# A change to a kernel

A Trainium2 kernel in raw Bass. Each change is traced through the code before it is run; then its result is given, and at the end why.

## The inputs

The reference program's inputs, by name, type and shape:

~~~text
x: float32 [100000, 64]
src: int32 [25000]
dst: int32 [25000]
edge_attr_3: float32 [25000, 3]
edge_weight: float32 [25000]
L0_gnn_w_proj: float32 [4, 64, 64]
L0_gnn_radial_score: float32 [4, 64]
L0_gnn_tangential_score: float32 [4, 64]
L0_gnn_radial_distance_scale: float32 []
L0_gnn_w_out: float32 [64, 64]
L1_gnn_nb_W: float32 [3, 64, 64]
L1_gnn_nb_b: float32 [3, 64]
L1_gnn_self_W: float32 [3, 64, 64]
L1_gnn_self_b: float32 [3, 64]
L1_gnn_att1_W: float32 [3, 128, 64]
L1_gnn_att1_b: float32 [3, 64]
L1_gnn_att2_W: float32 [3, 64, 1]
L1_gnn_att2_b: float32 [3, 1]
~~~

## The kernel

This version passes the check below. Parts that the changes do not touch are left out, as marked.

~~~python
from contextlib import ExitStack
import numpy as np
import concourse.bass as bass
from concourse import mybir
F32 = mybir.dt.float32
BF16 = mybir.dt.bfloat16
I32 = mybir.dt.int32
ALU = mybir.AluOpType
ACT = mybir.ActivationFunctionType
AX = mybir.AxisListType
ds = bass.ds
P = 128
N, F = 100000, 64
E = 25000
HEADS, LAYERS = 4, 3
H8 = 2 * HEADS
GAMMA, ZETA = -0.45, 1.05
LN_EPS = 1e-5
TE = 126
CARRY = TE
T = 200
HT = T // 2
SLOTS = T * TE
C = 4
NCH = T // C
RING = 5
DEEP = 24
ROWF = 2 * F + 1
GRP = 5
NG = T // GRP
EP_ = 125
PAIRS_IN = 2 * 16 * T // RING
ROWS_IN = PAIRS_IN + 16 * T // RING
SORT = 32768
SW = SORT // P
HALF = N // 2
OFFSET = 1 << 23
FLIP = -2147483648 + 32767
NOWHERE = 2.0e6
FAR = 1.0e6
T1 = 196
SL1 = T1 * P
RB1 = SL1 // 256
NC1 = T1 // C
USE_DST, USE_PUT, USE_POS = 0, 1, 2
LOW = -1.0e38
HUGE = 3.4028234663852886e38
HC = 8
KC = T // HC
SCAN = KC * TE
RW = 8
DCH = 96
DB = NCH
DA = DCH - DB
TAILP = (N - P * RW * DCH) // (2 * RW)
assert P * RW * DCH + 2 * RW * TAILP == N
def build(nc, a, out):
    ctx = ExitStack()
    with ctx:
        def sb(name, shape, dt=F32):
            return ctx.enter_context(nc.sbuf_tensor(name, shape, dt))
        def sem(name):
            return ctx.enter_context(nc.semaphore(name))
        def dram(name, shape, dt=F32):
            return nc.dram_tensor(name, shape, dt, kind="Internal").ap()
        def at(ap, offset, pattern):
            return bass.AP(tensor=ap.tensor, offset=offset, ap=pattern)
        key_d = dram("keys", (2, SORT))
        e_d = dram("edge_rows", (E, ROWF))
        dstf_d = dram("dst_float", (E, 1))
        NTROW = 128 + T * 128 + 128
        node_d = dram("tile_nodes", (2, NTROW))
        flag_d = dram("tile_flags", (2, 2, T))
# ... lines 74 to 84 left out
        S = regs[:, :].bitcast(BF16).rearrange("p (t e) -> p t e", e=P)
# ... lines 86 to 91 left out
        KA, KB = b1[:, 0:512], b1[:, 512:1024]
        NI = b1[:, 1024:1536].bitcast(I32)
        NF = b1[:, 1536:2048]
        EI = b1[:, 2048:2560].bitcast(I32)
        T1t, T2t = b1[:, 2560:3072], b1[:, 3072:3584]
        SG = b1[:, 4352:4368]
        PI = b1[:, 4368:4369].bitcast(I32)
        PB = b1[:, 4369:4376].bitcast(I32)
        TR = b1[0:HT, 4400:4400 + 512].bitcast(I32)
# ... lines 101 to 105 left out
        ND = ndf[:, 0:254].rearrange("r (q j) -> r q j", j=127)
# ... lines 107 to 109 left out
        NE = b1[0:HT, 9080:9080 + 252].rearrange("r (q j) -> r q j", j=126)
        NLt = b1[0:HT, 9600:9602]
        FUt = b1[0:HT, 9602:9604]
        NX = ndf[0:RB1, 254:512]
        NXr = b2[0:RB1, 2000:2258]
        EX, EXr = b2[0:RB1, 2300:2556], b2[0:RB1, 2600:2856]
        NP, EP = b2[0:RB1, 2900:3158], b2[0:RB1, 3200:3456]
        SC, SN = b2[0:RB1, 3500:3756], b2[0:RB1, 3800:4056]
        FULL = b2[0:RB1, 4060:4061]
        N48 = b2[0:RB1, 4061:4062]
        SMB = b2[0:RB1, 4100:4228].bitcast(BF16)
        PIX = [b2[0:RB1, 4300 + k * RB1:4300 + (k + 1) * RB1] for k in range(2)]
        PADT = b1[0:1, 9700:9828]
        INIT = b1[0:100, 10000:11000]
        node = [sb("node0", [P, T])]
        scat_i = [sb(f"scat_i{o}", [P, n_], I32) for o, n_ in enumerate((T, T1))]
        own_i = sb("own_i", [P, T1], I32)
        far_i = sb("far_i", [P, T1], I32)
# ... lines 128 to 131 left out
        G = sb("G", [P, 2, C, 2, F])
        XC = sb("XC", [P, 2, C, 2, F])
        SQ = sb("SQ", [P, 2, C, 2, F])
        VS = sb("VS", [P, 2, C, F])
        TS = sb("TS", [P, 2, C, F])
# ... lines 137 to 141 left out
        GR = regs[:, 0:DEEP * 8 * F].rearrange("p (r c d f) -> p r c d f", c=C, d=2, f=F)
        ROW = b2[:, 6000:6000 + 2 * C * ROWF].rearrange("p (b c f) -> p b c f", b=2, f=ROWF)
        DT = [regs[0:F + 1, k * GRP * P:(k + 1) * GRP * P] for k in range(2)]
        SE = sb("SE", [P, T, 2])
        Zs = [t_[:, :, :, :, :].rearrange("p b c d f -> p (b c d f)").rearrange("p (c h f) -> p c h f", c=C, f=F) for t_ in (G, XC)]
        ZTs = [SQ[:, :, :, :, :].rearrange("p b c d f -> p (b c d f)"), den[:, 1024:2048]]
        LGP = regs[:, 9480:9480 + T * H8]
        BT = den[:, 3200:4000].rearrange("p (t h) -> p t h", h=HEADS)
        NB = [den[:, k * 512:(k + 1) * 512].rearrange("p (t e) -> p t e", e=P) for k in range(2)]
        STg = [den[:, 2048 + k * 512:2560 + k * 512].rearrange("p (t e) -> p t e", e=P) for k in range(2)]
        IDS = den[0:64, 0:SCAN + 2]
        SQn = den[0:64, 0:SCAN]
        SAME = regs[0:64, 0:SCAN + 1]
        NEG = regs[0:64, 3160:3160 + SCAN + 1]
        SL = regs[0:64, 6320:6320 + SCAN]
        SP_ = regs[0:64, 9480:9480 + SCAN]
# ... lines 158 to 160 left out
        FLS = den[0:F, 4000:4400].rearrange("f (t k) -> f t k", k=2)
        AF, AB, BF_, BB = [den[0:F, k * 200:(k + 1) * 200] for k in range(4)]
        CF = den[0:F, 1024:1424].rearrange("f (k t) -> f k t", k=2)
        CT = den[0:HT, 1424:1680].rearrange("r (q f) -> r q f", f=F)
        FLB = [sb(f"FLB{o}", [F, 2, T]) for o in range(1)]
# ... lines 166 to 170 left out
        TAB = regs[:, 9500:9884].bitcast(BF16).rearrange("p (k j) -> p k j", k=3)
        four = lambda ap: ap.rearrange("p c d f -> p (c d) f")
        LR = [[regs[:, 6400 + b * 768 + n_ * 256:6656 + b * 768 + n_ * 256].rearrange("p (k f) -> p k f", f=F) for n_ in range(3)] for b in range(2)]
# ... lines 174 to 177 left out
        QI = [regs[:, 11880 + k * T1:11880 + (k + 1) * T1].bitcast(I32) for k in range(3)]
        far_r = regs[:, 12468:12468 + T1]
        ER = regs[0:RB1, 12670:12798].bitcast(BF16).rearrange("r (q j) -> r q j", q=2)
        FT = [den[:, b * 256:(b + 1) * 256] for b in range(2)]
        F12 = [den[:, 512 + b * 512:1024 + b * 512] for b in range(2)]
        HH = [den[:, 1536 + b * 256:1792 + b * 256] for b in range(2)]
        RB = [XC[:, b, 0:2].rearrange("p c d f -> p (c d f)").bitcast(BF16) for b in range(2)]
        OH = [SQ[:, b, 0:2].rearrange("p c d f -> p (c d f)").bitcast(BF16) for b in range(2)]
        PICK = [den[:, 1024 + k * 256:1280 + k * 256] for k in range(C)]
        Z = [den[:, 2048 + b * 256:2304 + b * 256].rearrange("p (k f) -> p k f", f=F) for b in range(2)]
        MR, PF, PB_, MT, DEGR = [den[0:RB1, 2560 + k * 256:2816 + k * 256] for k in range(5)]
        B1, B2, CARF, CARB = [den[0:1, 3840 + k * 100:3840 + k * 100 + RB1] for k in range(4)]
        X2 = den[0:1, 4240:4242]
        SUM = [G[:, b, 0:2].rearrange("p c d f -> p (c d) f") for b in range(2)]
# ... lines 192 to 198 left out
        farf = sb("farf", [P, T1])
        steps = sb("steps", [P, 256])
        row_of = sb("row_of", [P, 1])
        perm_i = [perm0, VAL1[:, :].bitcast(I32)]
        posv = VAL0[:, :]
        smr = sb("smr", [RB1, 257])
        SWAP = sb("SWAP", [P, P])
# ... lines 206 to 218 left out
        bank = [ctx.enter_context(nc.psum_tensor(f"bank{i}", [P, 512], F32)) for i in range(8)]
        s = {}
        def signal(name):
            if name not in s:
                s[name] = sem(name)
            return s[name]
# ... lines 225 to 239 left out
        def staged(n, stages):
            for i in range(n + max(lag for lag, _ in stages)):
                for lag, fn in stages:
                    if 0 <= i - lag < n:
                        fn(i - lag)
        def flat8(t_, b):
            return t_[:, b].rearrange("p c d f -> p (c d f)")
        def pair_major(t_):
            return t_[:, 0:T1].rearrange("p (c h q) -> p q h c", q=2, h=2)
        def by_pair(t_):
            return t_.rearrange("p (q h) f -> p q h f", h=2)
        def by_half(t_):
            return t_.rearrange("p (h q) f -> p q h f", h=2)
        def early(c):
            return isinstance(c, int) and c < 2
        def tiles(c, shift=0):
            return slice(c * C + shift, c * C + shift + C) if isinstance(c, int) else ds(c * C + shift, C)
        def one(c, k):
            return slice(c * C + k, c * C + k + 1) if isinstance(c, int) else ds(c * C + k, 1)
        def bc(ap, n):
            return ap.unsqueeze(len(ap.shape)).broadcast_to([*ap.shape, n])
        ctx.enter_context(nc.allow_non_contiguous_dma(reason="columns of flags, biases and ends of tiles"))
        block = ctx.enter_context(nc.Block())
        def dense_rows(ap, c):
            if isinstance(c, int):
                return ap[0:P * RW * DCH, :].rearrange("(p c r) f -> c p r f", c=DCH, r=RW)[c]
            return ap[0:P * RW * DCH, :].rearrange("(p c r) f -> c p r f", c=DCH, r=RW)[ds(c, 1)].rearrange("o p r f -> (o p) r f")
        def dense_tail(ap, u):
            return ap[P * RW * DCH:N, :].rearrange("(p u r) f -> u p r f", u=2, r=RW)[u]
        dBuf = list(zip(dX, dC, dQ))
        assert all(len(range(k, DA + 2, 3)) == (DA + 2) // 3 for k in range(3))
        RUN_A, RUN_B = ("da", 0, 0), ("da", DA + 2, (DA + 2) // 3)
        LOOP_A, LOOP_B = ("dl", 0, 0), ("dl", DB, DB // 2)
        def dense_stores(k):
            return len(range(k, DA + 2, 3))
        def dense_first(v, tag, c, k, n, j, buf):
            X_, C_, _ = buf[k]
            v.wait_ge(signal(f"{tag[0]}_in{k}"), (j + (tag[2] + 1)) * 16)
            v.tensor_reduce(dstat[0:n, k, 0], X_[0:n], AX.X, ALU.add)
            v.drain()
            v.scalar_tensor_tensor(C_[0:n], dstat[0:n, k, 0].unsqueeze(2).broadcast_to([n, RW, F]), -1.0 / F,
                                   X_[0:n], ALU.mult, ALU.add).then_inc(signal(f"{tag[0]}_cen"), 1)
        def dense_second(v, tag, c, k, n, buf):
            v.wait_ge(signal(f"{tag[0]}_sq"), c + (tag[1] + 1))
            v.tensor_reduce(dstat[0:n, k, 1], buf[k][2][0:n], AX.X, ALU.add).then_inc(signal(f"{tag[0]}_var"), 1)
        def dense_third(v, tag, c, k, n, buf):
            X_, C_, _ = buf[k]
            v.wait_ge(signal(f"{tag[0]}_std"), c + (tag[1] + 1))
            v.reciprocal(dstat[0:n, k, 2], dstat[0:n, k, 2])
            v.drain()
            v.scalar_tensor_tensor(C_[0:n], C_[0:n], 0.0,
                                   dstat[0:n, k, 2].unsqueeze(2).broadcast_to([n, RW, F]), ALU.max, ALU.mult)
            v.drain()
            v.tensor_tensor(X_[0:n], X_[0:n], C_[0:n], ALU.add).then_inc(signal(f"{tag[0]}_done"), 1)
        def dense_square(s_, tag, c, k, n, buf):
            s_.wait_ge(signal(f"{tag[0]}_cen"), c + (tag[1] + 1))
            s_.activation(buf[k][2][0:n], buf[k][1][0:n], ACT.Square).then_inc(signal(f"{tag[0]}_sq"), 1)
        def dense_root(s_, tag, c, k, n, buf):
            s_.wait_ge(signal(f"{tag[0]}_var"), c + (tag[1] + 1))
            s_.activation(dstat[0:n, k, 2], dstat[0:n, k, 1], ACT.Sqrt, bias=eps_c[0:n, :], scale=1.0 / F).then_inc(signal(f"{tag[0]}_std"), 1)
        def dense_sp(sp, tag, src, dst):
            t_ = tag
            def load(c, k, j):
                if j is not None:
                    sp.wait_ge(signal(f"{t_[0]}_out{k}"), (j + t_[2]) * 16)
                if isinstance(c, int) and c >= DA:
                    sp.dma_start(dX[k][0:TAILP], dense_tail(src, c - DA)).then_inc(signal(f"{t_[0]}_in{k}"), 16)
                else:
                    sp.dma_start(dX[k], dense_rows(src, c)).then_inc(signal(f"{t_[0]}_in{k}"), 16)
            def store(c, k):
                sp.wait_ge(signal(f"{t_[0]}_done"), c + (t_[1] + 1))
                if isinstance(c, int) and c >= DA:
                    sp.dma_start(dense_tail(dst, c - DA), dX[k][0:TAILP]).then_inc(signal(f"{t_[0]}_out{k}"), 16)
                else:
                    sp.dma_start(dense_rows(dst, c), dX[k]).then_inc(signal(f"{t_[0]}_out{k}"), 16)
            for c in range(3):
# ... lines 316 to 327 left out
        def dense_dve(v, tag):
            t_, parts = tag, lambda c: P if not isinstance(c, int) or c < DA else TAILP
            dense_first(v, t_, 0, 0, P, 0, dBuf)
            dense_first(v, t_, 1, 1, P, 0, dBuf)
# ... lines 332 to 345 left out
        def dense_act(s_, tag):
            t_, parts = tag, lambda c: P if not isinstance(c, int) or c < DA else TAILP
            dense_square(s_, t_, 0, 0, P, dBuf)
            turns = (DA - 1) // 3
            with s_.Fori(0, turns) as j:
                for k in range(3):
                    dense_square(s_, t_, j * 3 + k + 1, (k + 1) % 3, P, dBuf)
                    dense_root(s_, t_, j * 3 + k, k, P, dBuf)
            for c in range(3 * turns, DA + 2):
                if c + 1 < DA + 2:
                    dense_square(s_, t_, c + 1, (c + 1) % 3, parts(c + 1), dBuf)
                dense_root(s_, t_, c, c % 3, parts(c), dBuf)
        def pairs_sp(sp):
            for c in range(NCH + 1):
                if c < NCH:
                    b = c % 2
                    if c >= 2:
                        sp.wait_ge(signal(f"dl_out{b}"), 16 * (c // 2))
                    sp.dma_start(dBuf[b][0], dense_rows(a["x"], c + DA)).then_inc(signal(f"dl_in{b}"), 16)
                if c:
                    e, b = c - 1, (c - 1) % 2
                    sp.wait_ge(signal("g_row"), e + 1)
                    sp.dma_start(at(e_d, e * C * ROWF, [[T * ROWF, EP_], [1, C * ROWF]]),
                                 ROW[0:EP_, b].rearrange("p c f -> p (c f)")).then_inc(signal(f"e_out{b}"), 16)
                    sp.wait_ge(signal("dl_done"), e + 1)
                    sp.dma_start(dense_rows(x1_d, e + DA), dBuf[b][0]).then_inc(signal(f"dl_out{b}"), 16)
            for b in range(2):
                sp.wait_ge(signal(f"dl_out{b}"), 16 * (NCH // 2))
        def norm_dve(v, tag, c, b, dtag, buf, rows):
            flat = lambda t_: t_[:, b].rearrange("p c d f -> p (c d) f")
            v.tensor_reduce(stat[:, b, 0], rows, AX.X, ALU.add)
            v.drain()
            v.scalar_tensor_tensor(flat(XC), bc(stat[:, b, 0], F), -1.0 / F, rows, ALU.mult, ALU.add).then_inc(signal(f"{tag}_cen"), 1)
            if c:
                dense_third(v, dtag, c - 1, 1 - b, P, buf)
            v.wait_ge(signal(f"{tag}_sq"), c + 1)
            v.tensor_reduce(stat[:, b, 1], flat(SQ), AX.X, ALU.add).then_inc(signal(f"{tag}_var"), 1)
            dense_first(v, dtag, c, b, P, c // 2, buf)
            v.wait_ge(signal(f"{tag}_std"), c + 1)
            v.reciprocal(stat[:, b, 2], stat[:, b, 2])
            v.drain()
            v.scalar_tensor_tensor(flat(XC), flat(XC), 0.0, bc(stat[:, b, 2], F), ALU.max, ALU.mult)
            v.drain()
        def norm_act(s_, tag, c, b, dtag, buf):
            if c:
                dense_root(s_, dtag, c - 1, 1 - b, P, buf)
            s_.wait_ge(signal(f"{tag}_cen"), c + 1)
            s_.activation(SQ[:, b], XC[:, b], ACT.Square).then_inc(signal(f"{tag}_sq"), 1)
            s_.wait_ge(signal(f"{tag}_var"), c + 1)
            s_.activation(stat[:, b, 2], stat[:, b, 1], ACT.Sqrt, bias=eps_c[:, :], scale=1.0 / F).then_inc(signal(f"{tag}_std"), 1)
            dense_square(s_, dtag, c, b, P, buf)
        def pair_need(c):
            return (32 * C) * (c // RING + 1)
        def rows_need(q):
            return PAIRS_IN + (16 * GRP) * (q // RING + 1)
        def pairs(ap):
            return ap.rearrange("p c f -> p (c f)")
        def build_S_sp(sp, tag, o):
            def step(c, b, j):
                if not early(c):
                    sp.wait_ge(signal(f"{tag}_made{b}"), j)
                off = 128 + c * 512
                src = node_d[o:o + 1, off:off + 512] if isinstance(c, int) else node_d[o:o + 1, ds(off, 512)]
                sp.dma_start(NB[b].rearrange("p t e -> p (t e)"), src.broadcast_to([P, 512])).then_inc(signal(f"{tag}_ids{b}"), 16)
            pipelined(sp, [(0, step)])
        def build_S_dve(v, tag, o):
            def step(c, b, j):
                v.wait_ge(signal(f"{tag}_ids{b}"), (j + 1) * 16)
                v.tensor_tensor(S[:, tiles(c), :], NB[b], bc(node[o][:, tiles(c)], P), ALU.is_equal).then_inc(signal(f"{tag}_made{b}"), 1)
            pipelined(v, [(0, step)])
            v.drain()
            v.tensor_copy(SE[:, :, :], S[:, :, TE:])
            v.drain().then_inc(signal(f"{tag}_S"), 1)
        def carry_dve(v, tag, i=0):
            nl, fu = FLB[0][:, 0, :], FLB[0][:, 1, :]
            m = T - 1
            v.wait_ge(signal(f"{tag}_fl_c"), NCH * (i + 1))
            v.tensor_tensor(AF, nl, fu, ALU.mult)
            v.tensor_tensor(AB[:, 0:m], nl[:, 0:m], fu[:, 1:T], ALU.mult)
            v.tensor_tensor(BF_[:, 0:m], nl[:, 0:m], FLS[:, 0:m, 1], ALU.mult)
            v.tensor_tensor(BB[:, 0:m], nl[:, 0:m], FLS[:, 1:T, 0], ALU.mult)
            v.memset(CF[:, :, :], 0.0)
            v.drain()
            v.tensor_tensor_scan(CF[:, 0, 1:T], AF[:, 0:m], BF_[:, 0:m], 0.0, ALU.mult, ALU.add)
            v.tensor_tensor_scan(CF[:, 1, 0:m][:, ::-1], AB[:, 0:m][:, ::-1], BB[:, 0:m][:, ::-1], 0.0, ALU.mult, ALU.add)
            v.drain().then_inc(signal(f"{tag}_carry"), 1)
            v.wait_ge(signal(f"{tag}_carry_t"), i + 1)
            v.tensor_copy(CT.rearrange("r q f -> r (q f)"), bank[0][0:HT, 0:256]).then_inc(signal(f"{tag}_carry"), 1)
        def carry_pe(pe, tag, i=0):
            pe.wait_ge(signal(f"{tag}_carry"), 2 * i + 1)
            for q in range(4):
                ins = pe.transpose(bank[0][0:HT, q * F:(q + 1) * F], CF[:, q // 2, (q % 2) * HT:(q % 2 + 1) * HT], ident[0:F, 0:F])
            ins.then_inc(signal(f"{tag}_carry_t"), 1)
        def carry_sp(sp, tag, big, i=0):
            sp.wait_ge(signal(f"{tag}_carry"), 2 * i + 2)
            for q in range(4):
                sp.dma_start(big[CARRY + q // 2:CARRY + q // 2 + 1, (q % 2) * HT:(q % 2 + 1) * HT, :], CT[:, q, :]).then_inc(signal(f"{tag}_carried"), 16)
        def L0_sp(sp):
            for h in range(H8):
# ... lines 445 to 448 left out
                sp.dma_start(IDS[rows, SCAN + 1:SCAN + 2], at(node_d, 128 + KC * 128, [[KC * 128, HC], [1, 1]])).then_inc(signal("scan_ids"), 16)
            for n_ in range(2):
                sp.wait_ge(signal("ends_up"), n_ + 1)
                sp.dma_start(crow[0:1, 0:320], ccol[0:64, 0:5]).then_inc(signal("ends_row"), 16)
                sp.wait_ge(signal("carry_row"), n_ + 1)
                sp.dma_start(ccol[0:64, 5:7], carr[0:1, 0:128]).then_inc(signal("carry_col"), 16)
            sp.dma_start(FLB[0][:, :, :], at(flag_d, 0, [[0, F], [1, 2 * T]])).then_inc(signal("flags"), 16)
            sp.wait_ge(signal("alpha_out"), 4)
            build_S_sp(sp, "s0", 0)
            carry_sp(sp, "m", big1)
        def L0_pool(g, top):
            def step(c, b, j):
                g.wait_ge(signal("n_rows"), c + 1)
                g.sem_inc(signal("turn"), 1)
                for k in range(C):
                    g.indirect_dma_start(x1_d, bass.IndirectOffsetOnAxis(ap=idx_s[:, b, k:k + 1], axis=0), G[:, b, k, 0, :], None,
                                         bounds_check=top, oob_is_err=False).then_inc(signal(f"n_out{b}"), 16)
            pipelined(g, [(0, step)])
            for b in range(2):
                g.wait_ge(signal(f"n_out{b}"), 16 * C * (NCH // 2))
            g.sem_inc(signal("x1_fixed"), 1)
        def segment_ends(v, data, op0, op1, first, mask):
            v.tensor_tensor_scan(SP_, mask[:, 0:SCAN], data, first, op0, op1)
            v.tensor_tensor_scan(SQn[:, ::-1], mask[:, 1:SCAN + 1][:, ::-1], data[:, ::-1], first, op0, op1)
            v.drain()
            v.tensor_copy(ccol[0:64, 0:1], SP_[:, SCAN - 1:SCAN])
            v.tensor_copy(ccol[0:64, 1:2], SQn[:, 0:1]).then_inc(signal("ends_up"), 1)
        def row_carry(v, n_, is_max):
            R = crow[0:1, 0:320].rearrange("o (q k) -> o q k", k=5)
            last, frst, lp, ln_, full = [R[:, :, k] for k in range(5)]
            m = 63
            A_, B_ = carr[0:1, 128:192], carr[0:1, 192:256]
            A2_, B2_ = carr[0:1, 256:320], carr[0:1, 320:384]
            O = carr[0:1, 0:128].rearrange("o (q k) -> o q k", k=2)
            first = LOW if is_max else 0.0
            v.wait_ge(signal("ends_row"), 16 * (n_ + 1))
            v.memset(O, first)
            v.tensor_tensor(A_[:, 0:m], lp[:, 1:64], full[:, 0:m], ALU.mult)
            v.tensor_tensor(A2_[:, 0:m], ln_[:, 0:m], full[:, 1:64], ALU.mult)
            if is_max:
# ... lines 489 to 495 left out
                op0, op1 = ALU.add, ALU.max
            else:
                v.tensor_tensor(B_[:, 0:m], lp[:, 1:64], last[:, 0:m], ALU.mult)
                v.tensor_tensor(B2_[:, 0:m], ln_[:, 0:m], frst[:, 1:64], ALU.mult)
# ... lines 500 to 503 left out
            v.drain().then_inc(signal("carry_row"), 1)
            v.wait_ge(signal("carry_col"), 16 * (n_ + 1))
        def L0_dve(v):
            v.wait_ge(signal("e_in"), 16 * 3)
            for c in range(NCH):
                b = c % 2
                v.wait_ge(signal(f"ring{c % RING}"), pair_need(c))
                rows = GR[:, c % DEEP]
                norm_dve(v, "g", c, b, LOOP_A, dBuf, rows.rearrange("p c d f -> p (c d) f"))
# ... lines 513 to 555 left out
            for q in range(4):
                n_ = min(8, KC - 8 * q)
                v.wait_ge(signal("sm_back"), q + 1)
                B = bank[4 + q % 2][0:TE, 0:n_ * 64].rearrange("p (k r h c) -> p k r h c", r=2, h=HEADS, c=HC)
# ... lines 560 to 567 left out
            def weigh(c, b, j):
                if not early(c):
                    v.wait_ge(signal("m_tp"), c - 1)
                v.tensor_tensor(Zs[b], big1[:, tiles(c), :].unsqueeze(2).broadcast_to([P, C, HEADS, F]),
                                bc(BT[:, tiles(c), :], F), ALU.mult).then_inc(signal("m_z"), 1)
# ... lines 573 to 575 left out
            def guard(c, b, j):
                v.wait_ge(signal("n_sum"), c + 1)
                x_ = bank[b][:, 0:C * F]
                hi, lo = pairs(VS[:, b]), SQ[:, b].rearrange("p c d f -> p (c d f)")[:, 0:C * F]
                v.tensor_scalar(hi, x_, 0.0, HUGE, ALU.max, ALU.min)
                v.tensor_scalar(lo, x_, 0.0, -HUGE, ALU.min, ALU.max)
                v.drain()
                v.tensor_tensor(hi, hi, lo, ALU.add).then_inc(signal("n_safe"), 1)
            def renew(c, b, j):
                v.wait_ge(signal("n_proj"), c + 1)
                if not early(c):
                    v.wait_ge(signal(f"n_out{b}"), j * (16 * C))
                v.tensor_tensor(G[:, b, :, 0, :], bank[4 + b][:, 0:C * F].rearrange("p (c f) -> p c f", f=F), big2[:, tiles(c), :], ALU.add)
                v.tensor_copy(idx_s[:, b, :], scat_i[0][:, tiles(c)])
                v.drain().then_inc(signal("n_rows"), 1)
            pipelined(v, [(0, guard), (2, renew)])
        def L0_act(s_):
# ... lines 593 to 597 left out
            def rows_t(q):
                b = q % 2
                s_.wait_ge(signal("d_tp"), q + 1)
                if q >= 2:
                    s_.wait_ge(signal("d_lg"), q - 1)
                s_.activation(DT[b][:, 0:3 * P], bank[2 * b][0:F + 1, 0:3 * P], ACT.Copy)
                s_.activation(DT[b][:, 3 * P:5 * P], bank[2 * b + 1][0:F + 1, 0:2 * P], ACT.Copy).then_inc(signal("d_ev"), 1)
            def logits(q):
                s_.wait_ge(signal("d_lg"), q + 1)
                s_.activation(LGPk[:, q % GRP * GRP:(q % GRP + 1) * GRP, :, q // GRP],
                              bank[4 + q % 2][:, 0:GRP * H8].rearrange("p (k h) -> p k h", h=H8), ACT.Copy).then_inc(signal("lg_ready"), 1)
            LGPk = LGP.rearrange("p (k h c) -> p k h c", k=KC, h=H8)
            staged(NG, [(0, rows_t), (1, logits)])
            SLk = SL.rearrange("q (k e) -> q k e", e=TE)
            for q in range(7):
                n_ = min(4, KC - 4 * q)
                s_.wait_ge(signal("sm_t"), q + 1)
                s_.activation(SLk[:, 4 * q:4 * q + n_, :], bank[q % 2][0:64, 0:n_ * P].rearrange("q (k e) -> q k e", e=P)[:, :, 0:TE], ACT.Copy).then_inc(signal("sm_in"), 1)
            s_.wait_ge(signal("sm_sub"), 1)
            s_.activation(SL, SL, ACT.Exp).then_inc(signal("sm_exp"), 1)
            def out_t(c, b, j):
                s_.wait_ge(signal("m_tp"), c + 1)
                s_.activation(ZTs[b][:, 0:512], bank[2 * b][:, :], ACT.Copy)
                s_.activation(ZTs[b][:, 512:1024], bank[2 * b + 1][:, :], ACT.Copy).then_inc(signal("m_ev"), 1)
            def out_v(c, b, j):
                s_.wait_ge(signal("m_mm"), c + 1)
                s_.activation(pairs(VS[:, b]), bank[4 + b][:, 0:C * F], ACT.Copy, scale=1.0 / HEADS).then_inc(signal("m_v"), 1)
                s_.activation(big1[:, tiles(c), :], bank[4 + b][:, 0:C * F].rearrange("p (c f) -> p c f", f=F), ACT.Copy, scale=1.0 / HEADS)
            pipelined(s_, [(0, out_t), (1, out_v), (2, lambda c, b, j: ends_act(s_, "m", c, b, j))])
            def widen(c, b, j):
                if not early(c):
                    s_.wait_ge(signal("n_sum"), c - 1)
                    s_.sem_inc(signal("turn"), 1)
                s_.activation(STg[b], S[:, tiles(c), :], ACT.Copy).then_inc(signal("n_st"), 1)
            def out_g(c, b, j):
                s_.wait_ge(signal("n_tp"), c + 1)
                s_.activation(pairs(TS[:, b]), bank[2 + b][:, 0:C * F], ACT.Copy).then_inc(signal("n_gt"), 1)
            s_.wait_ge(signal("m_carry_t"), 1)
            pipelined(s_, [(0, widen), (1, out_g)])
        def ends_act(s_, tag, c, b, j, base=0):
            s_.wait_ge(signal(f"{tag}_fl"), c + (base + 1))
            s_.sem_inc(signal("turn"), 1)
            s_.activation(FLS[:, tiles(c), :], bank[6 + b][0:F, 0:2 * C].rearrange("f (c k) -> f c k", k=2), ACT.Copy).then_inc(signal(f"{tag}_fl_c"), 1)
        def ends_pe(pe, tag, ready, c, b, j, base=0, base2=0):
            pe.wait_ge(signal(ready), c + (base + 1))
            if not early(c):
                pe.wait_ge(signal(f"{tag}_fl_c"), c + (base2 - 1))
            pe.sem_inc(signal("turn"), 1)
            for k in range(C):
                ins = pe.matmul(bank[6 + b][0:F, 2 * k:2 * k + 2], VS[:, b, k, :], SE[:, one(c, k), :].rearrange("p o k -> p (o k)"), start=True, stop=True)
            ins.then_inc(signal(f"{tag}_fl"), 1)
        def L0_pe(pe):
            def turn(q):
                b = q % 2
                pe.wait_ge(signal(f"ring{q % RING}"), rows_need(q))
                if q >= 2:
                    pe.wait_ge(signal("d_ev"), q - 1)
                for k in range(GRP):
                    ins = pe.transpose(bank[2 * b + k // 3][0:F + 1, (k % 3) * P:(k % 3 + 1) * P], big[:, q * GRP + k, 0:F + 1], ident[:, :])
                ins.then_inc(signal("d_tp"), 1)
            def score(q):
                b = q % 2
                pe.wait_ge(signal("d_ev"), q + 1)
                if q >= 2:
                    pe.wait_ge(signal("lg_ready"), q - 1)
                for k in range(GRP):
                    ins = pe.matmul(bank[4 + b][:, k * H8:(k + 1) * H8], DT[b][:, k * P:(k + 1) * P], A2[0:F + 1, :], start=True, stop=True)
                ins.then_inc(signal("d_lg"), 1)
# ... lines 666 to 685 left out
            def turn_z(c, b, j):
                pe.wait_ge(signal("m_z"), c + 1)
                for q in range(2):
                    for k in range(C):
                        ins = pe.transpose(bank[2 * b + q][:, k * P:(k + 1) * P], Zs[b][:, k, 2 * q:2 * q + 2, :].rearrange("p h f -> p (h f)"), ident[:, :])
                ins.then_inc(signal("m_tp"), 1)
            def project(c, b, j):
                pe.wait_ge(signal("m_ev"), c + 1)
                for k in range(C):
                    for q in range(2):
                        ins = pe.matmul(bank[4 + b][:, k * F:(k + 1) * F], ZTs[b][:, q * 512 + k * P:q * 512 + (k + 1) * P], wm[:, q, :],
                                        start=(q == 0), stop=(q == 1))
                ins.then_inc(signal("m_mm"), 1)
# ... lines 699 to 701 left out
            def total(c, b, j):
                pe.wait_ge(signal("n_st"), c + 1)
                for k in range(C):
                    ins = pe.matmul(bank[b][:, k * F:(k + 1) * F], STg[b][:, k, :], big1[:, one(c, k), :].rearrange("p o f -> p (o f)"), start=True, stop=True)
                ins.then_inc(signal("n_sum"), 1)
            def turn_g(c, b, j):
                pe.wait_ge(signal("n_safe"), c + 1)
                for q in range(C // 2):
                    ins = pe.transpose(bank[2 + b][:, q * P:(q + 1) * P], pairs(VS[:, b, 2 * q:2 * q + 2, :]), ident[:, :])
                ins.then_inc(signal("n_tp"), 1)
            def out_proj(c, b, j):
                pe.wait_ge(signal("n_gt"), c + 1)
                if not early(c):
                    pe.wait_ge(signal("n_rows"), c - 1)
                for q in range(C // 2):
                    ins = pe.matmul(bank[4 + b][:, q * P:(q + 1) * P], pairs(TS[:, b, 2 * q:2 * q + 2, :]), wo[:, :], start=True, stop=True)
                ins.then_inc(signal("n_proj"), 1)
            pe.wait_ge(signal("m_carried"), 16 * 4)
            pipelined(pe, [(0, total), (1, turn_g), (2, out_proj)])
        def order1_tiles_sp(sp):
            sp.wait_ge(signal("decoded1"), 1)
            sp.dma_start(at(same_d, 0, [[256, RB1], [1, 256]]), SMB).then_inc(signal("flags1"), 16)
            sp.dma_start(cross_d, smr[48:49, 256:257]).then_inc(signal("flags1"), 16)
        def ring_need(use, i):
            k = i % RING
            return ROWS_IN + (16 * C) * (use * len(range(k, NC1, RING)) + i // RING + 1)
        def ahead(g, use, order, issue):
            for i, c in enumerate(order):
                landed = signal(f"ring{i % RING}")
                if i >= RING:
                    g.wait_ge(landed, ring_need(use, i - RING))
                for u in range(C * c, C * c + C):
                    issue(u).then_inc(landed, 16)
        def ahead_done(eng, use):
            for k in range(RING):
                eng.wait_ge(signal(f"ring{k}"), ROWS_IN + (16 * C) * ((use + 1) * len(range(k, NC1, RING))))
        FORWARD, REVERSED = list(range(NC1)), list(range(NC1))[::-1]
        def order_of(l):
            return REVERSED if l else FORWARD
        def half_need(b, l, i):
            return 16 * (l * len(range(b, NC1, 2)) + i // 2 + 1)
        def L1_pool(g, top):
            ahead(g, USE_POS, FORWARD, lambda u: g.indirect_dma_start(
                DCc[:, u:u + 1], None, pos_d, bass.IndirectOffsetOnAxis(ap=far_i[:, u:u + 1], axis=0), bounds_check=top, oob_is_err=False))
            ahead_done(g, USE_POS)
            g.sem_inc(signal("pos_in"), 1)
            for c in range(NC1):
# ... lines 749 to 751 left out
                for k in range(C):
                    for d, ix in enumerate((own_i, far_i)):
                        grp, u = d * C + k, tile_of(c, k)
                        g.indirect_dma_start(G[:, b, grp // 2, grp % 2, :], None, x1_d, bass.IndirectOffsetOnAxis(ap=ix[:, u:u + 1], axis=0),
                                             bounds_check=top, oob_is_err=False).then_inc(signal(f"h_in{b}"), 16)
            g.wait_ge(signal("pos_split"), 1)
            for c in range(NC1):
# ... lines 759 to 765 left out
            for c in range(NC1):
                b = c % 2
                g.wait_ge(signal("q2_fin"), c + 1)
                for k in range(C):
                    u = tile_of(c, k)
                    g.indirect_dma_start(out, bass.IndirectOffsetOnAxis(ap=scat_i[1][:, u:u + 1], axis=0), SUM[b][:, k, :], None,
                                         bounds_check=top, oob_is_err=False).then_inc(signal(f"f_out{b}"), 16)
            for b in range(2):
                g.wait_ge(signal(f"f_out{b}"), 16 * C * len(range(b, NC1, 2)))
        def sums_of(ap, c):
            return ap[C * P * c:C * P * (c + 1), :].rearrange("(k e) f -> e k f", e=P)
        def tile_of(c, grp):
            return C * c + 2 * (grp % 2) + grp // 2
        def L1_sp(sp):
# ... lines 780 to 810 left out
            for l in range(LAYERS):
                def spread(c, l=l):
                    b = c % 2
                    if l or c >= 2:
                        sp.wait_ge(signal("o_hot"), l * NC1 + c - 1)
                    sp.dma_start(RB[b], row_d[:, C * P * c:C * P * (c + 1)].broadcast_to([P, C * P])).then_inc(signal(f"o_ids{b}"), 16)
                def store(c, l=l):
                    sp.wait_ge(signal("q_out"), l * NC1 + c + 1)
                    sp.dma_start(sums_of(xt_d[l], c), TS[:, c % 2]).then_inc(signal(f"q_stored{c % 2}"), 16)
                def load(c):
                    b = c % 3
                    if c >= 3:
                        sp.wait_ge(signal("q2_fin"), c - 2)
                    sp.dma_start(LR[b][0].rearrange("p k f -> p (k f)"), base_d[c]).then_inc(signal(f"q2_ld{b}"), 16)
                    for n_ in range(2):
                        sp.dma_start(LR[b][1 + n_], sums_of(xt_d[n_], c)).then_inc(signal(f"q2_ld{b}"), 16)
                if l < 2:
                    staged(NC1, [(0, spread), (5, store)])
                    for b in range(2):
                        sp.wait_ge(signal(f"q_stored{b}"), 16 * len(range(b, NC1, 2)) * (l + 1))
                    sp.sem_inc(signal("table"), 1)
                else:
                    for b in range(2):
                        sp.wait_ge(signal(f"h_stored{b}"), 16 * len(range(b, NC1, 2)))
                    staged(NC1, [(0, spread), (2, load)])
        def L1_dve(v):
# ... lines 837 to 883 left out
            for l in range(LAYERS):
                rowsum_dve(v, l)
                aggregate_dve(v, l)
                if l < 2:
                    v.wait_ge(signal("s_bt"), NC1 * (l + 1))
                    for c in REVERSED:
                        lo, hi = 2 * P * c, 2 * P * (c + 1)
                        v.drain()
                        v.tensor_tensor_scan(ownT[:, lo:hi][:, ::-1], sameB[:, lo + 1:hi + 1][:, ::-1], ownT[:, lo:hi][:, ::-1],
                                             ownT[:, hi:hi + 1] if c < NC1 - 1 else 0.0, ALU.mult, ALU.max).then_inc(signal("h_own"), 1)
        def rowsum_dve(v, l):
            v.wait_ge(signal("r_sig"), l + 1)
# ... lines 896 to 899 left out
            def both(i0, i1):
                v.tensor_tensor_scan(PF, smr[:, 0:256], MT, i0, ALU.mult, ALU.add)
                v.tensor_tensor_scan(PB_[:, ::-1], smr[:, 1:257][:, ::-1], MT[:, ::-1], i1, ALU.mult, ALU.add)
                return v.drain()
# ... lines 904 to 948 left out
        def aggregate_dve(v, l):
            def hot(c):
                v.wait_ge(signal(f"o_ids{c % 2}"), half_need(c % 2, l, c))
                if c >= 2:
                    v.wait_ge(signal("o_mm"), l * NC1 + c - 1)
                v.tensor_scalar(OH[c % 2], RB[c % 2], row_of[:, 0:1], None, ALU.is_equal).then_inc(signal("o_hot"), 1)
# ... lines 955 to 967 left out
            def scan(c):
                lo, hi = 2 * P * c, 2 * P * (c + 1)
                if c:
                    v.wait_ge(signal("s_scan"), l * NC1 + c)
                v.wait_ge(signal("z_t"), l * NC1 + c + 1)
                v.tensor_tensor_scan(ownT[:, lo:hi], sameB[:, lo:hi], bank[c % 2][:, 0:256], ownT[:, lo - 1:lo] if c else 0.0, ALU.mult, ALU.add).then_inc(signal("s_scan"), 1)
                if c == NC1 - 1:
                    v.drain().then_inc(signal("s_last"), 1)
                    v.wait_ge(signal("s_swap"), l + 1)
                    v.scalar_tensor_tensor(ownT[:, hi - 1:hi], bank[6][:, 480:481], crossB[:, 0:1], ownT[:, hi - 1:hi], ALU.mult, ALU.add)
                    v.drain().then_inc(signal("s_last"), 1)
            def final(c):
                b, d = c % 2, c % 3
                v.wait_ge(signal(f"q2_ld{d}"), 48 * (c // 3 + 1))
                v.tensor_tensor(LR[d][1], LR[d][1], LR[d][2], ALU.add)
                v.wait_ge(signal("s_bt"), l * NC1 + c + 1)
                if c >= 2:
                    v.wait_ge(signal(f"f_out{b}"), 16 * C * (c // 2))
                v.tensor_tensor(SUM[b], bank[6 + b][:, 0:256].rearrange("p (k f) -> p k f", f=F), LR[d][0], ALU.add)
                v.drain()
                v.tensor_tensor(by_pair(SUM[b]), by_pair(SUM[b]), by_half(LR[d][1]), ALU.add).then_inc(signal("q2_fin"), 1)
# ... lines 989 to 993 left out
                def fill(i, l=l, order=order):
                    c, b = order[i], i % 2
                    if l == 0:
                        norm_act(s_, "h", c, b, LOOP_B, bBuf)
                        s_.wait_ge(signal("h_xc"), c + 1)
                        s_.activation(far[:, C * c:C * c + C, :].rearrange("p k f -> p (k f)"), flat8(XC, b)[:, 256:512], ACT.Copy).then_inc(signal("h_cc"), 1)
                    s_.wait_ge(signal("h_t"), l * NC1 + i + 1)
                    if l == 0:
                        s_.activation(ownT[:, 256 * c:256 * c + 256], bank[b][:, 0:256], ACT.Copy)
                    s_.activation(FT[b], bank[b][:, 256:512], ACT.Copy).then_inc(signal("h_e1"), 1)
                def e2(i, l=l):
                    b = i % 2
                    s_.wait_ge(signal("h_m1"), l * NC1 + i + 1)
                    s_.activation(F12[b][:, 0:256], bank[2 + b][:, 0:256], ACT.Relu, bias=bias1[:, 0, l:l + 1])
                    s_.activation(F12[b][:, 256:512], bank[2 + b][:, 256:512], ACT.Relu, bias=bias1[:, 1, l:l + 1]).then_inc(signal("h_e2"), 1)
                def e3(i, l=l):
                    b = i % 2
                    s_.wait_ge(signal("h_m2"), l * NC1 + i + 1)
                    if l or i >= 2:
                        s_.wait_ge(signal("h_m3"), l * NC1 + i - 1)
                    s_.activation(HH[b], bank[4 + b][:, 0:256], ACT.Relu, bias=bias2[:, l:l + 1]).then_inc(signal("h_e3"), 1)
# ... lines 1015 to 1024 left out
                def rows(c, l=l):
                    b = c % 2
                    s_.wait_ge(signal("s_bt"), l * NC1 + c + 1)
                    if l or c >= 2:
                        s_.wait_ge(signal(f"q_stored{b}"), half_need(b, l, c) - 16)
                    s_.activation(by_half(TS[:, b]), by_pair(bank[6 + b][:, 0:256].rearrange("p (k f) -> p k f", f=F)), ACT.Copy).then_inc(signal("q_out"), 1)
                if l < 2:
                    staged(NC1, [(0, rows)])
        def L1_pe(pe):
# ... lines 1034 to 1038 left out
            for l in range(LAYERS):
                order = order_of(l)
                def turn(i, l=l, order=order):
# ... lines 1042 to 1048 left out
                    else:
                        pe.wait_ge(signal(f"ring{i % RING}"), ring_need(USE_POS + l, i))
                        for q in range(2):
                            ins = pe.transpose(bank[b][:, (2 + q) * P:(3 + q) * P], far[:, C * c + 2 * q:C * c + 2 * q + 2, :].rearrange("p h f -> p (h f)"), ident[:, :])
                    ins.then_inc(signal("h_t"), 1)
                def m1(i, l=l, order=order):
                    c, b = order[i], i % 2
                    pe.wait_ge(signal("h_e1"), l * NC1 + i + 1)
                    if l:
                        pe.wait_ge(signal("h_own"), (l - 1) * NC1 + i + 1)
                    if l or i >= 2:
                        pe.wait_ge(signal("h_e2"), l * NC1 + i - 1)
                    pe.matmul(bank[2 + b][:, 0:256], wb[:, 0, l, :], ownT[:, 256 * c:256 * c + 256], start=True, stop=True)
                    pe.matmul(bank[2 + b][:, 256:512], wb[:, 1, l, :], FT[b], start=True, stop=True).then_inc(signal("h_m1"), 1)
                def m2(i, l=l):
                    b = i % 2
                    pe.wait_ge(signal("h_e2"), l * NC1 + i + 1)
                    if l or i >= 2:
                        pe.wait_ge(signal("h_e3"), l * NC1 + i - 1)
                    pe.matmul(bank[4 + b][:, 0:256], at1[:, 0, l, :], F12[b][:, 0:256], start=True, stop=False)
                    pe.matmul(bank[4 + b][:, 0:256], at1[:, 1, l, :], F12[b][:, 256:512], start=False, stop=True).then_inc(signal("h_m2"), 1)
                def m3(i, l=l, order=order):
                    c = order[i]
                    pe.wait_ge(signal("h_e3"), l * NC1 + i + 1)
                    pe.matmul(bank[6][0:RB1, 0:256], at2[:, l, 48 - c:48 - c + RB1], HH[i % 2], start=(i == 0), stop=(i == NC1 - 1)).then_inc(signal("h_m3"), 1)
# ... lines 1074 to 1086 left out
                def bring(c, l=l):
                    b = c % 2
                    pe.wait_ge(signal("o_hot"), l * NC1 + c + 1)
                    if c >= 2:
                        pe.wait_ge(signal("o_val"), l * NC1 + c - 1)
                    for k in range(C):
                        for part in range(3):
                            ins = pe.matmul(bank[2 + 2 * b + k // 2][:, (k % 2) * 256:(k % 2) * 256 + 256], OH[b][0:RB1 + 1, k * P:(k + 1) * P],
                                            TAB[0:RB1 + 1, part, :], start=(part == 0), stop=(part == 2))
                    ins.then_inc(signal("o_mm"), 1)
                def turn_z(c, l=l):
                    b = c % 2
                    pe.wait_ge(signal("z_done"), l * NC1 + c + 1)
                    if c >= 2:
                        pe.wait_ge(signal("s_scan"), l * NC1 + c - 1)
                    for q in range(2):
                        ins = pe.transpose(bank[b][:, q * P:(q + 1) * P], Z[b][:, 2 * q:2 * q + 2, :].rearrange("p h f -> p (h f)"), ident[:, :])
                    ins.then_inc(signal("z_t"), 1)
# ... lines 1105 to 1120 left out
        def _(sp):
# ... lines 1122 to 1143 left out
            sp.wait_ge(signal("floats_made"), 1)
            sp.dma_start(dstf_d[0:full * SW, :].rearrange("(p j) w -> p (j w)", j=SW), NF[0:full, 0:SW]).then_inc(signal("tables_out"), 16)
            sp.dma_start(dstf_d[full * SW:E, :].rearrange("(p j) w -> p (j w)", p=1), NF[full:full + 1, 0:part]).then_inc(signal("tables_out"), 16)
            sp.dma_start(pos_d.rearrange("(p j) w -> p (j w)", p=100), INIT).then_inc(signal("tables_out"), 16)
            sp.wait_ge(signal("sorted"), 1)
# ... lines 1149 to 1168 left out
        def _(v):
# ... lines 1170 to 1209 left out
            def exchange(cur, oth, d):
                x = cur.rearrange("p (g t d) -> p g t d", t=2, d=d)
                y = oth.rearrange("p (g t d) -> p g t d", t=2, d=d)
                v.drain()
                v.tensor_tensor(y[:, :, 0, :], x[:, :, 0, :], x[:, :, 1, :], ALU.min)
                v.tensor_tensor(y[:, :, 1, :], x[:, :, 0, :], x[:, :, 1, :], ALU.max)
                return oth, cur
# ... lines 1217 to 1304 left out
            v.wait_ge(signal("tiles_turned"), 2)
            halves = lambda b_: b_[:, 0:T1].rearrange("p (q h c) -> p q h c", q=2, h=2)
            v.tensor_scalar(pair_major(own_i), halves(bank[5]), float(N - 1), None, ALU.min)
            v.tensor_copy(pair_major(scat_i[1]), halves(bank[3]))
            v.tensor_copy(pair_major(perm_i[1]), halves(bank[4]))
            flags = [bank[5][0:1, 200 + k * RB1:200 + (k + 1) * RB1] for k in range(3)]
            v.tensor_copy(link[:, :], flags[0])
# ... lines 1312 to 1333 left out
        def _(s_):
            s_.wait_ge(signal("scores_t"), 1)
            s_.activation(wT, bank[6][0:F, :], ACT.Copy).then_inc(signal("scores_c"), 1)
            s_.wait_ge(signal("scores_t"), 2)
            s_.activation(A2[0:F, :], bank[7][0:F, 0:H8], ACT.Copy).then_inc(signal("scores_c"), 1)
            L0_act(s_)
            L1_act(s_)
        @block.tensor
        def _(pe):
# ... lines 1343 to 1363 left out
            for o_, t_, r_ in ((bank[3][0:RB1, 0:258], NX, NXr), (bank[4][0:RB1, 0:256], EX, EXr)):
                pe.matmul(o_, PIX[0], t_, start=True, stop=False)
                ins = pe.matmul(o_, PIX[1], r_, start=False, stop=True)
            ins.then_inc(signal("laid1"), 1)
            pe.wait_ge(signal("decoded"), 1)
            for n_, t_ in enumerate((NTt, SIt, Et)):
                for h in range(2):
                    ins = pe.transpose(bank[n_][:, h * HT:(h + 1) * HT], t_[:, h, :], ident[0:HT, 0:HT])
            ins.then_inc(signal("tiles_turned"), 1)
            pe.wait_ge(signal("decoded1"), 1)
            for n_, t_ in enumerate((SC, EP, NP[:, 1:257])):
                for q in range(2):
                    pe.transpose(bank[3 + n_][:, q * RB1:(q + 1) * RB1], t_[:, q * P:(q + 1) * P], ident[0:RB1, 0:RB1])
            for n_, t_ in enumerate((smr[:, 0:1], FULL, smr[:, 256:257])):
                ins = pe.matmul(bank[5][0:1, 200 + n_ * RB1:200 + (n_ + 1) * RB1], t_, ident[0:RB1, 0:RB1], start=True, stop=True)
            ins.then_inc(signal("tiles_turned"), 1)
            L0_pe(pe)
            L1_pe(pe)
        @block.gpsimd
        def _(g):
            top = g.to_reg(N - 1)
            for o in range(2):
                g.iota(EI[:, o * SW:(o + 1) * SW], [[1, SW]], base=0, channel_multiplier=SW)
            g.iota(PI, [[0, 1]], base=0, channel_multiplier=1)
            g.iota(posn, [[P, T1]], base=0, channel_multiplier=1)
            g.iota(stepn, [[1, 256]], base=0, channel_multiplier=0)
            g.memset(ident[:, :], 0.0)
            g.memset(SWAP[:, :], 0.0)
            for k in range(2):
                g.memset(PIX[k], 0.0)
            g.drain()
            g.tensor_copy(posv, posn)
            g.tensor_copy(steps[:, :], stepn)
            g.affine_select(ident[:, :], ident[:, :], [[-1, P]], ALU.not_equal, 1.0, base=0, channel_multiplier=1)
            g.affine_select(SWAP[:, 0:F], SWAP[:, 0:F], [[-1, F]], ALU.not_equal, 1.0, base=-F, channel_multiplier=1)
            g.affine_select(SWAP[:, F:P], SWAP[:, F:P], [[-1, F]], ALU.not_equal, 1.0, base=0, channel_multiplier=1)
            g.affine_select(PIX[0][:, 0:49], PIX[0][:, 0:49], [[-1, 49]], ALU.not_equal, 1.0, base=0, channel_multiplier=1)
            g.affine_select(PIX[1], PIX[1], [[1, RB1]], ALU.not_equal, 1.0, base=-146, channel_multiplier=1)
            g.drain().then_inc(signal("iotas"), 1)
            g.wait_ge(signal("e_in"), 16 * 3)
            for c in range(NCH):
                landed = signal(f"ring{c % RING}")
                if c >= RING:
                    g.wait_ge(landed, pair_need(c - RING))
                if c >= DEEP:
                    g.wait_ge(signal("g_row"), c - DEEP + 1)
                for k in range(C):
                    for d in range(2):
                        g.indirect_dma_start(GR[:, c % DEEP, k, d, :], None, a["x"],
                                             bass.IndirectOffsetOnAxis(ap=by_e[d][:, c * C + k:c * C + k + 1], axis=0),
                                             bounds_check=top, oob_is_err=False).then_inc(landed, 16)
            g.wait_ge(signal("indices_ready"), 1)
            g.wait_ge(signal("tables_out"), 16 * 3)
            g.wait_ge(signal("nodes_out"), 16 * 5)
            g.wait_ge(signal("flags1"), 32)
            for b in range(2):
                g.wait_ge(signal(f"e_out{b}"), 16 * (NCH // 2))
            for q in range(NG):
                landed = signal(f"ring{q % RING}")
                if q >= RING:
                    g.wait_ge(landed, rows_need(q - RING))
                for t in range(q * GRP, (q + 1) * GRP):
                    g.indirect_dma_start(big[:, t, :], None, e_d, bass.IndirectOffsetOnAxis(ap=perm0[:, t:t + 1], axis=0),
                                         bounds_check=top, oob_is_err=False).then_inc(landed, 16)
            for k in range(RING):
                g.wait_ge(signal(f"ring{k}"), ROWS_IN)
            ahead(g, USE_DST, FORWARD, lambda u: g.indirect_dma_start(
                farf[:, u:u + 1], None, dstf_d, bass.IndirectOffsetOnAxis(ap=perm_i[1][:, u:u + 1], axis=0), bounds_check=top, oob_is_err=False))
            ahead(g, USE_PUT, FORWARD, lambda u: g.indirect_dma_start(
                pos_d, bass.IndirectOffsetOnAxis(ap=scat_i[1][:, u:u + 1], axis=0), posv[:, u:u + 1], None, bounds_check=top, oob_is_err=False))
            ahead_done(g, USE_PUT)
            g.tensor_copy(far_i[:, :], farf[:, :])
            g.drain()
            L0_pool(g, top)
            L1_pool(g, top)
mid_side, end_side = [], []
_INS = ["x", "src", "dst", "edge_weight", "L0_gnn_w_proj", "L0_gnn_radial_score", "L0_gnn_tangential_score",
        "L0_gnn_radial_distance_scale", "L0_gnn_w_out", "L1_gnn_nb_W", "L1_gnn_nb_b", "L1_gnn_self_W",
        "L1_gnn_self_b", "L1_gnn_att1_W", "L1_gnn_att1_b", "L1_gnn_att2_W", "L1_gnn_att2_b"]
def kernel(**inputs):
    import concourse.bacc as bacc
    from concourse.bass_utils import run_bass_kernel_spmd
    nc = bacc.Bacc("TRN2", target_bir_lowering=False, num_devices=1)
    arrays, a = {}, {}
    for name in _INS:
        value = np.ascontiguousarray(inputs[name])
        if value.ndim == 0:
            value = value.reshape(1)
        arrays["in_" + name] = value
        a[name] = nc.dram_tensor("in_" + name, value.shape, mybir.dt.from_np(value.dtype), kind="ExternalInput").ap()
    out = nc.dram_tensor("out_0", (N, F), F32, kind="ExternalOutput").ap()
    del mid_side[:], end_side[:]
    build(nc, a, out)
    r = run_bass_kernel_spmd(nc, [arrays], core_ids=[0])
    return r.results[0]["out_0"]
~~~

## The check

Each version is built for the chip and then run in the instruction-level simulator with its race detector on. The run must end, and the outputs must be finite and agree with the reference within bounds. A version can fail by a data race, a semaphore race, a deadlock, NaN or inf, wrong values, a read of memory that it has not written, or a refusal by the build. The simulator fills memory that was never written with NaN and refuses most reads of bytes that still belong to an earlier tile.

## Change 1, to the kernel above

~~~diff
--- before.py
+++ after.py
@@ -31,6 +31,7 @@
 EP_ = 125
 PAIRS_IN = 2 * 16 * T // RING
 ROWS_IN = PAIRS_IN + 16 * T // RING
+FIRST = 49
 SORT = 32768
 SW = SORT // P
 HALF = N // 2
@@ -396,8 +397,10 @@
             dense_square(s_, dtag, c, b, P, buf)
         def pair_need(c):
             return (32 * C) * (c // RING + 1)
+        def first_in(k, n_=FIRST):
+            return PAIRS_IN + (16 * C) * len(range(k, n_, RING))
         def rows_need(q):
-            return PAIRS_IN + (16 * GRP) * (q // RING + 1)
+            return first_in(q % RING) + (16 * GRP) * (q // RING + 1)
         def pairs(ap):
             return ap.rearrange("p c f -> p (c f)")
         def build_S_sp(sp, tag, o):
@@ -1414,6 +1417,17 @@
                                              bounds_check=top, oob_is_err=False).then_inc(landed, 16)
             g.wait_ge(signal("indices_ready"), 1)
             g.wait_ge(signal("tables_out"), 16 * 3)
+            def fetch_dst(c0, c1):
+                for c in range(c0, c1):
+                    landed = signal(f"ring{c % RING}")
+                    if c - c0 >= RING:
+                        g.wait_ge(landed, first_in(c % RING, c - RING + 1) if c0 == 0 else ring_need(USE_DST, c - RING))
+                    for u in range(C * c, C * c + C):
+                        g.indirect_dma_start(farf[:, u:u + 1], None, dstf_d, bass.IndirectOffsetOnAxis(ap=perm_i[1][:, u:u + 1], axis=0),
+                                             bounds_check=top, oob_is_err=False).then_inc(landed, 16)
+            fetch_dst(0, FIRST)
+            for k in range(RING):
+                g.wait_ge(signal(f"ring{k}"), first_in(k))
             g.wait_ge(signal("nodes_out"), 16 * 5)
             g.wait_ge(signal("flags1"), 32)
             for b in range(2):
@@ -1427,8 +1441,6 @@
                                          bounds_check=top, oob_is_err=False).then_inc(landed, 16)
             for k in range(RING):
                 g.wait_ge(signal(f"ring{k}"), ROWS_IN)
-            ahead(g, USE_DST, FORWARD, lambda u: g.indirect_dma_start(
-                farf[:, u:u + 1], None, dstf_d, bass.IndirectOffsetOnAxis(ap=perm_i[1][:, u:u + 1], axis=0), bounds_check=top, oob_is_err=False))
             ahead(g, USE_PUT, FORWARD, lambda u: g.indirect_dma_start(
                 pos_d, bass.IndirectOffsetOnAxis(ap=scat_i[1][:, u:u + 1], axis=0), posv[:, u:u + 1], None, bounds_check=top, oob_is_err=False))
             ahead_done(g, USE_PUT)
~~~

### Trace

1. The diff, in order.
   - `FIRST = 49` is a new constant, equal to `NC1 = 196/4 = 49`.
   - `first_in(k, n_)` is new. `rows_need(q)` changes base from `PAIRS_IN` to `first_in(q % RING)`. It is the PE's wait in `turn` and Pool's own wait in the rows loop, on `ring0..4`.
   - `fetch_dst(0, FIRST)` is added on Pool after `indices_ready` and `tables_out`. It reads `dstf_d` and `perm_i[1]`, writes `farf`, and increments `ring0..4`. A wait for `first_in(k)` on each ring follows.
   - `ahead(g, USE_DST, ...)` after the rows loop is removed. The preceding wait `g.wait_ge(signal(f"ring{k}"), ROWS_IN)` stays as it was.

2. Ring totals in the old order. `PAIRS_IN = 2*16*200/5 = 1280`: 10 chunks per ring at 128 each. Rows: 40 values of q, 8 per ring at 80 each, so 640 and `ROWS_IN = 1920`. DST adds 64 per chunk: 10 chunks on rings 0 to 3 (640) and 9 on ring 4 (576). PUT therefore starts from 2560, or 2496 on ring 4.

3. Totals in the new order. After pairs: 1280. After `fetch_dst`: 1920, ring 4 at 1856. After rows: 2560, ring 4 at 2496. `ring_need(USE_PUT, 0) = 1920 + 64*(10+0+1) = 2624 = 2560+64`. For ring 4, `ring_need(USE_PUT, 4) = 1920 + 64*(9+0+1) = 2560 = 2496+64`. The later counts still agree, so no deadlock comes from them.

4. Waits inside `fetch_dst`. c=0..4: none. c=5: `first_in(0, 1) = 1280+64 = 1344`, which is chunk 0 landed. c=24: `first_in(4, 20)` counts 4, 9, 14, 19, giving 1536, which is chunk 19 landed. c=48: `first_in(3, 44)` counts 3..43, nine chunks, giving 1856. All are reachable. The `ring_need` branch is never taken because c0 is 0.

5. Data of the moved fetch. `dstf_d` is written by two DMAs on `tables_out` and `pos_d` by a third; `g.wait_ge(signal("tables_out"), 16 * 3)` still stands ahead of the fetch. `perm_i[1]` is written by `v.tensor_copy(pair_major(perm_i[1]), halves(bank[4]))`. Where `indices_ready` is raised is left out, so that edge is not judged. `farf` is its own tensor, and its printed reader, `g.tensor_copy(far_i[:, :], farf[:, :])`, follows `ahead_done`. Indices cover `[:, u:u+1]` for u=0..195, within `T1`. The operand forms are those of the removed call, and `bounds_check` is unchanged.

6. Who else waits on the rings while the first DST chunks are issued? DVE does: `v.wait_ge(signal(f"ring{c % RING}"), pair_need(c))`, at c=45 for `ring0 >= 128*10 = 1280`. Pool's last pair trips waited only for the chunk five before: c=49 waits `pair_need(44)=1152` on ring 4. So chunks 45..49 can all be in flight when the loop ends, with each ring proven only to 1152.

7. Formerly the next ring increments came after `g.wait_ge(signal(f"e_out{b}"), 16 * (NCH // 2))`. Those stores wait on `g_row`, so DVE had gone through its pair waits. Now `fetch_dst` precedes the `e_out` wait. The remaining backpressure at c=49 is `g_row >= 26`, so it does not prove that DVE has taken chunk 45. `indices_ready` could close this only if it were raised after the pair loop; its position is not printed. `tables_out` follows `floats_made`, `sorted` and similar setup signals, none of which visibly orders the pair loop. Without such an edge, ring0 at 1152 gets up to 128 from pair chunk 45 and 64 from DST chunk 0. DVE's 1280 could then be met with 64 of the pairs' increments missing. This is open, and strong.

8. The join after rows is fully printed. For q=35 on ring0, Pool first waits `rows_need(30) = 1920 + 80*7 = 2480`, then issues five row gathers worth 80. Likewise q=36..39 on rings 1..4; ring 4 waits for 1856+560 = 2416. Then comes `wait_ge(ring k, ROWS_IN)` with 1920. Every ring was already at 2480, or 2416 on ring 4, so this wait holds back nothing. Formerly 1920 was exactly the finished rows count.

9. `ahead(g, USE_PUT, ...)` then runs i=0..4 with no wait, since `if i >= RING` fails. Four scatters, 64 in all, go onto ring0 while q=35 may still be in flight. PE waits `rows_need(35) = 1920 + 80*8 = 2560` on ring0 in `turn`. From 2480 it needs 80. One row gather (16) plus four PUT scatters (64) also makes 80, with four tiles of `big` not landed.

10. Can queue order close step 9? The Trainium skill's DMA page says that DMAs on one engine or queue are not ordered in completion, and that two in flight on one semaphore can let a wait pass early. Issue order on Pool therefore gives no guarantee. PE sends nothing back to Pool between the rows loop and PUT: the rows loop waits only on its own rings, and all of `big` is filled without a PE signal. No printed edge separates PE's wait from PUT's increments.

11. Does the old DST-to-PUT join show the same overlap? There the DST tail and PUT head shared rings too, but no wait asked for the DST final value alone. The next wait, `ring_need(USE_PUT, 0)`, is the total of everything issued so far on the ring, so only all increments meet it. The new rows-to-PUT join differs because PE waits for the intermediate 2560.

12. The new wait `first_in(k)` after `fetch_dst` (1920, ring 4 1856) is the full total of pairs and DST. It separates DST from rows, so `rows_need(0)=2000` is met only by q=0. That join closes.

13. Weighing. Buffers, shapes and totals hold. The join of pairs and DST lost its `e_out` ordering, and would be met first unless `indices_ready` supplies it. The join of rows and PUT has a stale constant, 1920 where the ring stands at 2560 (2496 on ring 4), on every schedule. In both, a consumer's wait can be met by increments of another transfer. Stale data in `GR` or `big` would be the consequence, but the ambiguous wait comes first. The expected failure is a semaphore race on `ring{k}`.

Verdict before the run: it fails with a semaphore race (chance of passing: 7 in 100).

### Result

The version failed with a semaphore race.

~~~text
SemaphoreRace: DVE (I-3411) waits for semaphore $172 ring0 >= 1280, which can be met by Pool (I-18619) (incremented it to 1168), Pool (I-18620) (incremented it to 1184), Pool (I-18621) (incremented it to 1200), Pool (I-18622) (incremented it to 1216), Pool (I-18623) (incremented it to 1232), Pool (I-18624) (incremented it to 1248), Pool (I-18625) (incremented it to 1264), Pool (I-18626) (incremented it to 1280) and also by Pool (I-18619) (incremented it to 1168), Pool (I-18620) (incremented it to 1184), Pool (I-18621) (incremented it to 1200), Pool (I-18622) (incremented it to 1216), Pool (I-18623) (incremented it to 1232), Pool (I-18624) (incremented it to 1248), Pool (I-18625) (incremented it to 1264), Pool (I-18626) (incremented it to 1280), Pool (I-18669) (incremented it to 1296), Pool (I-18670) (incremented it to 1312), Pool (I-18671) (incremented it to 1328), Pool (I-18672) (increm
~~~

## Trying a fix

Steps 6 and 7 found this: DVE's `ring0 >= 1280` is `pair_need(45)`; Pool's I-18619 to I-18626 carry 1152 to 1280, and I-18669 onward are `fetch_dst` increments issued unproven; the message is cut. Steps 8 and 9 name the same slip at `ROWS_IN`, mended too.

~~~diff
--- before.py
+++ after.py
@@ -1426,4 +1426,6 @@
                         g.indirect_dma_start(farf[:, u:u + 1], None, dstf_d, bass.IndirectOffsetOnAxis(ap=perm_i[1][:, u:u + 1], axis=0),
                                              bounds_check=top, oob_is_err=False).then_inc(landed, 16)
+            for k in range(RING):
+                g.wait_ge(signal(f"ring{k}"), PAIRS_IN)
             fetch_dst(0, FIRST)
             for k in range(RING):
@@ -1441,5 +1443,5 @@
                                          bounds_check=top, oob_is_err=False).then_inc(landed, 16)
             for k in range(RING):
-                g.wait_ge(signal(f"ring{k}"), ROWS_IN)
+                g.wait_ge(signal(f"ring{k}"), first_in(k) + 16 * T // RING)
             ahead(g, USE_PUT, FORWARD, lambda u: g.indirect_dma_start(
                 pos_d, bass.IndirectOffsetOnAxis(ap=scat_i[1][:, u:u + 1], axis=0), posv[:, u:u + 1], None, bounds_check=top, oob_is_err=False))
~~~

Pool now proves 1280 on each ring before `fetch_dst`, and 2560 (2496 on ring 4) before PUT. Later increments are then ordered after those that DVE and PE count, and both totals are reachable without either consumer. The remaining risk is `perm_i[1]`: the moved fetch no longer follows `e_out`, so it leans on `indices_ready`, whose raise is not printed. That it covers this tile is likely. Chance of passing: 87 in 100.

The patched version passed the check.

The pass confirms that the patched version is free of the reported race; it was not run on a chip. The `PAIRS_IN` wait cures the fault and gives up only the overlap with the pairs' tail. The rows-to-PUT hunk was not tested alone. "Without either consumer" is false for DVE: late pair gathers wait for `g_row`, and the rows wait for `e_out`. That `indices_ready` covers `perm_i[1]` was a guess at left-out lines.

## Why change 1 failed

The rule is in the Trainium skill's DMA page: completions are unordered, and DMAs sharing a semaphore can fill each other's count. An uncounted increment is safe only after the wait or after the increments it counted. Before the change, the `e_out{b}` wait stood between the pairs and the next use of the rings. On a chip, stale `GR` rows could be read: harm is possible, not run.

The trace in hindsight. The forecast of a semaphore race was right, and steps 6 and 7 decided it. Step 7 left open whether the unprinted position of `indices_ready` supplied an order; the result settles that it did not. Step 7 is wrong that `tables_out` follows `sorted`: the printed wait for `sorted` comes after the three DMAs that raise `tables_out`. Its conclusion does not rest on this. Steps 8 to 10 named a second fault at the rows-to-PUT join. The message does not report it, and the patched version removes it, but no run showed it by itself.

To carry over. When a batch of DMAs on shared semaphores is moved, check for each consumer's wait that every increment it does not count is ordered after the increments it counts, or after the wait itself. Here, waiting on each ring for the full total of the previous batch gives the first of these orders. Recompute each later join constant as well.
